# A change to a kernel

A Trainium2 kernel in raw Bass for eight cores. Each change is traced through the code before it is run; then its result is given, and at the end why.

## The inputs

From the reference program:

~~~python
kernel_name = 'mk_seq_postln_d1_jaxref_1024_9fe1a7'
~~~

The reference program's inputs, by name, type and shape, before any split over the cores:

~~~text
L0_attn_x: float32 [8, 4096, 1024]
L0_attn_Wq: float32 [1024, 1024]
L0_attn_bq: float32 [1024]
L0_attn_Wk: float32 [1024, 1024]
L0_attn_bk: float32 [1024]
L0_attn_Wv: float32 [1024, 1024]
L0_attn_bv: float32 [1024]
L0_attn_Wo: float32 [1024, 1024]
L0_attn_bo: float32 [1024]
L0_ffn_wqkv: float32 [2, 1024, 1536]
L0_ffn_q_scale: float32 [2, 64]
L0_ffn_k_scale: float32 [2, 64]
L0_ffn_wo: float32 [2, 512, 1024]
L0_ffn_ln_g: float32 [2, 1024]
L0_ffn_ln_b: float32 [2, 1024]
L0_ffn_w1: float32 [2, 1024, 5460]
L0_ffn_b1: float32 [2, 5460]
L0_ffn_w2: float32 [2, 2730, 1024]
L0_ffn_b2: float32 [2, 1024]
~~~

## The kernel

This version passes the check below. Parts that the changes do not touch are left out, as marked.

~~~python
import numpy as np
import ml_dtypes
import concourse.bass as bass
import concourse.mybir as mybir
from concourse.bass_utils import run_bass_kernel_spmd
F32 = mybir.dt.float32
BF16 = mybir.dt.bfloat16
AF = mybir.ActivationFunctionType
ALU = mybir.AluOpType
AX = mybir.AxisListType
NCORE = 8
D = 1024
# ... lines 13 to 15 left out
def build_nc():
    nc = bass.Bass("TRN2", target_bir_lowering=False)
    def inp(name, shape, dt=F32):
        return nc.dram_tensor(name, list(shape), dt, kind="ExternalInput").ap()
# ... lines 20 to 28 left out
    ffn_h = {}
    for l in (0, 1):
        ffn_h[l] = dict(
            wqkv=inp(f"wqkv{l}", (D, 1536)), wof=inp(f"wof{l}", (512, D)),
            w1=inp(f"w1_{l}", (D, 5460)), w2=inp(f"w2_{l}", (2730, D)),
            b1a=inp(f"b1a{l}", (128, 22)), b1g=inp(f"b1g{l}", (128, 22)),
# ... lines 35 to 41 left out
    PS = nc.alloc_psum_tensor("PS", [128, 4096], F32)
    PSH = PS[:].bitcast(BF16)
    sba = nc.alloc_sbuf_tensor
    IDBF = sba("IDBF", [128, 128], BF16)
    MTRI = sba("MTRI", [128, 128], BF16)
    ONEBB = sba("ONEBB", [128, 128], BF16)
# ... lines 48 to 51 left out
    SM = {}
    for l in (0, 1):
        SM[l] = dict(
            b1a=sba(f"B1A{l}", [128, 22], F32), b1g=sba(f"B1G{l}", [128, 22], F32),
# ... lines 56 to 64 left out
    def nxt(name, shape, dt, at=None):
        offi = cur[0] if at is None else at
        t = nc.alloc_sbuf_tensor_at(name, list(shape), dt, offset=offi)
        if at is None:
            nb = shape[1] * (2 if dt == BF16 else 4)
            cur[0] = offi + (nb + 31) // 32 * 32
        return t
# ... lines 72 to 76 left out
    QV = [nxt(f"QV{i}", (128, 4096), BF16) for i in (0, 1)]
    KV = [nxt(f"KV{i}", (128, 4096), BF16) for i in (0, 1)]
# ... lines 79 to 86 left out
    BQR = nxt("BQR", (128, D), F32)
    BKR = nxt("BKR", (128, D), F32)
    assert cur[0] < LIMIT, f"S1 region overflow {cur[0]}"
    cur[0] = R0
    WQKV = nxt("WQKV", (128, 8 * 1536), BF16)
    WOF = nxt("WOF", (128, 4 * 1024), BF16)
    HT = [nxt(f"HT{i}", (128, 4096), BF16) for i in (0, 1)]
    QF = nxt("QF", (128, 2048), F32)
    KF = nxt("KF", (128, 2048), F32)
    QR = nxt("QR", (128, 2048), BF16)
    KR = nxt("KR", (128, 2048), BF16)
    VRA = nxt("VRA", (128, 2048), BF16)
    VRB = nxt("VRB", (128, 2048), BF16)
    QHB = nxt("QHB", (128, 2048), BF16)
    KHB = nxt("KHB", (128, 2048), BF16)
    QT2 = [nxt(f"QT2_{i}", (128, 2048), BF16) for i in (0, 1)]
# ... lines 103 to 109 stand in the diff
    QSC = nxt("QSC", (128, 64), F32)
    KSC = nxt("KSC", (128, 64), F32)
    T1Q = nxt("T1Q", (128, 2048), BF16)
    T2Q = nxt("T2Q", (128, 2048), BF16)
    T1K = nxt("T1K", (128, 2048), BF16)
    T2K = nxt("T2K", (128, 2048), BF16)
    raw0 = cur[0]
    PX = [nxt(f"PX{i}", (128, 1024), BF16) for i in range(4)]
    OW = nxt("OW", (128, 2048), BF16)
    OT = nxt("OT", (128, 2048), BF16)
    XRW = nxt("XRW", (128, 4096), F32)
    TRW = [nxt(f"TRW{i}", (128, 2048), F32, at=raw0 + 8192 * i) for i in range(4)]
    assert cur[0] < LIMIT, f"F1 region overflow {cur[0]}"
    cur[0] = R0
    W1S = nxt("W1S", (128, 8 * 5460), BF16)
    W2S = nxt("W2S", (128, 22 * 1024), BF16)
    ACTB = nxt("ACTB", (128, 22 * 512), BF16)
    H2B = nxt("H2B", (128, 4096), BF16)
    XC = nxt("XC", (128, 4096), F32)
# ... lines 129 to 139 left out
    def sem(name):
        return nc.semaphore(name).__enter__()
    def col3(h, a, b):
        return h.rearrange("(m p) t -> p m t", p=128)[:, :, a:b]
    ld_s = sem("ld_small"); ld_c = sem("ld_consts"); ones_set = sem("ones_set")
    wq_in = sem("wq_in"); wk_in = sem("wk_in"); wv_in = sem("wv_in"); wo_in = sem("wo_in")
    x_in = [sem(f"x_in{i}") for i in (0, 1)]; xr_in = sem("xr_in")
    fl_mm = sem("unit_mm"); fl_ev = sem("unit_drained")
    s_mm = sem("s_mm"); p_exp = sem("p_exp"); pv_mm = sem("pv_mm")
    arcp = sem("arcp"); atok = sem("atok"); rb_ok = sem("rb_ok"); r2_ok = sem("r2_ok")
    mu2 = sem("mu2"); ln_rs = sem("ln_rs"); x1_ap = sem("x1_ap"); x1_out = sem("x1_out")
    stage_end = sem("stage_end")
# ... lines 152 to 184 left out
    def s1_pe(pe):
        pe.wait_ge(ld_c, 32)
        pe.wait_ge(ones_set, 2)
        def unit_mm(kind, q, i, mc):
            n, bank, free = UNIT[(kind, q, i)]
            if mc == 0:
                if kind == "qk" and i == 0:
                    pe.wait_ge(x_in[q % 2], 16 * (q // 2 + 1))
# ... lines 193 to 208 left out
            o = PS[:, 1024 * bank:1024 * bank + 512]
# ... lines 210 to 219 left out
            else:
                lhs = ONEBB[:]
# ... lines 222 to 225 left out
        def idle_mm(p, qb, i, mc):
# ... lines 227 to 229 left out
            pe.matmul(PS[:, 1024 * bank:1024 * bank + 512], WQ[:, 0:128], WQ[:, 0:512],
                      start=True, stop=True)
        def transposes(T):
# ... lines 233 to 235 left out
            for qs in range(4):
                m = pe.transpose(PSH[:, 2048 * bank + qs * 128:2048 * bank + qs * 128 + 128],
                                 ATOK[T % 2][:, qs * 128:qs * 128 + 128], IDBF[:])
            m.then_inc(fl_mm, 1)
        def scores(p, qb, kc):
            c0 = 2048 + (kc % 2) * 1024
            for g in range(2):
                m = pe.matmul(PS[:, c0 + g * 512:c0 + g * 512 + 512],
                              KV[p % 2][64 * g:64 * g + 64, kc * 128:kc * 128 + 128],
                              QV[p % 2][64 * g:64 * g + 64, qb * 512:qb * 512 + 512],
                              start=True, stop=True, tile_position=(64 * g, 0))
            m.then_inc(s_mm, 1)
        def pv(B):
# ... lines 249 to 253 left out
            for g in range(2):
                ab = 512 + 1024 * g
                for qs in range(4):
                    m = pe.matmul(PS[:, ab + qs * 65:ab + qs * 65 + 65],
# ... lines 258 to 261 left out
        def block(p, qb, kc):
            B = 256 * p + 32 * qb + kc
# ... lines 264 to 299 left out
        for kind in ("sm", "sq"):
            for mc in range(8):
                unit_mm(kind, 7, 0, mc)
    def s1_dve(v):
        v.memset(ONEBB[:], 1.0).then_inc(ones_set, 1)
# ... lines 305 to 308 left out
        def evac(kind, q, i):
            n, bank, _ = UNIT[(kind, q, i)]
            o = PS[:, 1024 * bank:1024 * bank + 512]
            v.wait_ge(fl_mm, n + 1)
            if kind == "qk":
                dst, bias = ((QV, BQR), (KV, BKR))[i // 8]
                tau, nh = (i % 8) // 2, i % 2
                v.tensor_tensor(dst[q % 2][:, tau * 1024 + nh * 512:tau * 1024 + nh * 512 + 512],
                                o, bias[:, nh * 512:nh * 512 + 512], ALU.add).then_inc(fl_ev, 1)
            elif kind == "vt":
                d = VVT[q % 2][:].rearrange("p (g t k r) -> p t g k r", g=2, t=4, k=8,
                                            r=65)[:, :, :, i, 0:64]
                v.tensor_scalar(d, o.rearrange("p (t g d) -> p t g d", t=4, g=2),
                                BVT[:, i:i + 1], None, ALU.add).then_inc(fl_ev, 1)
            elif kind == "tp":
                up = UNS[(i // 8) % 2]
                for g in range(2):
                    for par in range(2):
                        s = PSH[64 * g:64 * g + 64, 2048 * bank:2048 * bank + 512].rearrange(
                            "p (t k r) -> p k t r", k=8, r=2)[:, :, :, par]
                        t0 = g * 256 + (i % 8) * 32
                        d = up[64 * par:64 * par + 64, :].rearrange(
                            "p (k t) -> p k t", t=512)[:, :, t0:t0 + 32]
                        m = v.tensor_copy(d, s)
                m.then_inc(fl_ev, 1)
            elif kind == "wo":
# ... lines 335 to 337 left out
                v.scalar_tensor_tensor(r, o, BOT[:, i:i + 1], r, ALU.add,
                                       ALU.add).then_inc(fl_ev, 1)
                v.wait_ge(fl_ev, n + 1)
                v.tensor_copy(RB[:, i * 512:i * 512 + 512], r).then_inc(rb_ok, 1)
            elif kind == "sm":
                v.tensor_scalar(MU[:], o, 1.0 / D, None, ALU.mult).then_inc(fl_ev, 1)
                for mc in range(8):
                    rb = RB[:, mc * 512:mc * 512 + 512]
                    m = v.tensor_tensor(rb, rb, rb, ALU.mult)
                m.then_inc(r2_ok, 1)
                v.wait_ge(fl_ev, n + 1)
                v.tensor_tensor(RS[:], MU[:], MU[:], ALU.mult).then_inc(mu2, 1)
            elif kind == "sq":
                v.wait_ge(mu2, q + 1)
                v.scalar_tensor_tensor(RS[:], o, 1.0 / D, RS[:], ALU.mult,
                                       ALU.subtract).then_inc(fl_ev, 1)
        def normalise(T):
            v.wait_ge(pv_mm, 32 * (T + 1))
            for g in range(2):
                ab = 512 + 1024 * g
                acc = PS[:, ab:ab + 260].rearrange("p (q e) -> p q e", e=65)
                v.reciprocal(NMX[:, 4 * g:4 * g + 4].rearrange("p (q e) -> p q e", e=1),
                             acc[:, :, 64:65]).then_inc(arcp, 1)
            for g in range(2):
                ab = 512 + 1024 * g
                acc = PS[:, ab:ab + 260].rearrange("p (q e) -> p q e", e=65)
                v.wait_ge(arcp, 2 * T + g + 1)
                m = v.tensor_tensor(
# ... lines 366 to 368 left out
                    .broadcast_to([128, 4, 64]), ALU.mult)
            m.then_inc(atok, 1)
        def apply(q, mc):
# ... lines 372 to 377 left out
            v.tensor_tensor(r, r, RS[:], ALU.mult).then_inc(x1_ap, 1)
# ... lines 379 to 401 left out
        for mc in range(8):
            apply(7, mc)
    def s1_act(a):
        def rstd(q):
            a.wait_ge(fl_ev, place("sq", q, 0) + 1)
            a.activation(RS[:], RS[:], AF.Ln, bias=EPS).then_inc(ln_rs, 1)
# ... lines 408 to 410 left out
        for B in range(2048):
# ... lines 412 to 414 left out
            c0 = 2048 + (B % 2) * 1024
# ... lines 416 to 418 left out
            a.activation(P4[B % 4][:], PS[:, c0:c0 + 1024], AF.Exp,
                         scale=1.0 / 1024.0).then_inc(p_exp, 1)
        rstd(7)
    def s1_pool(g):
        for t, s in ((IDBF, identf_h), (MTRI, mtri_h)):
            g.dma_start(t[:], s).then_inc(ld_c, 16)
        def load_x(q):
            g.dma_start(XPT[q % 2][:].rearrange("p (m t) -> p m t", t=512),
                        col3(xP_h, 512 * q, 512 * q + 512)).then_inc(x_in[q % 2], 16)
# ... lines 428 to 436 left out
    def s1_sp(s):
        for t, h in ((BQR, bqr_h), (BKR, bkr_h), (BVT, bvT_h), (BOT, boT_h)):
            s.dma_start(t[:], h).then_inc(ld_s, 16)
        for l in (0, 1):
            for k2 in ("b1a", "b1g", "b2T", "lngT", "lnbT"):
                s.dma_start(SM[l][k2][:], ffn_h[l][k2]).then_inc(ld_s, 16)
        for q in range(8):
            if q > 0:
                s.wait_ge(x1_out, 16 * 8 * q)
            s.dma_start(RT[:].rearrange("p (m t) -> p m t", t=512),
                        col3(xT_h, 512 * q, 512 * q + 512)).then_inc(xr_in, 16)
            for mc in range(8):
                s.wait_ge(x1_ap, 2 * (8 * q + mc) + 2)
                s.dma_start(xS["xA"][mc * 128:mc * 128 + 128, 512 * q:512 * q + 512],
                            RT[:, mc * 512:mc * 512 + 512]).then_inc(x1_out, 16)
# ... lines 452 to 458 stand in the diff
    rot_u = sem("rot_products"); rot_add = sem("rot_sums"); scl = sem("qk_scaled")
    p1_mm = sem("scores_for_max"); p1_mx = sem("max_taken"); mxc = sem("max_combined")
    diag_ok = sem("diag_ready"); f_s = sem("scores_t"); f_exp = sem("f_exp")
    sel = sem("masked"); f_pv = sem("f_pv"); f_orcp = sem("f_orcp"); f_onrm = sem("f_onrm")
    f_wo = sem("f_wo"); f_res = sem("f_res"); xr2_in = sem("xr2_in"); x2_out = sem("x2_out")
    def nblk(W, b):
        l, w = divmod(W, 8)
        return 156 * l + (4 * (b // 5) + min(b % 5, 4) if w == 0 else 16 + 20 * (w - 1) + b)
    def nmax(n, jj):
        l, r = divmod(n, 32)
        return 156 * l + (4 * r + max(0, jj - 1) if r < 4 else 16 + 5 * (r - 4) + jj)
    def big_unit(W, b):
        w = W % 8
        if b < 4 and w < 7:
# ... lines 473 to 489 left out
    def lead_units(l):
        W = 8 * l
        return ([("k", W, t) for t in range(4)] + [("q", W, t) for t in range(4)]
                + [("v", W, t) for t in range(4)] + [("k", W + 1, t) for t in range(4)]
                + [("tk", W, hp) for hp in range(4)] + [("tq", W, hp) for hp in range(4)])
    def tail_units(l):
        W = 8 * l + 7
        return [("ot", W, hp) for hp in range(4)] + [("wo", W, ct) for ct in range(8)]
# ... lines 498 to 501 left out
        bank, eng = f_pos[0] % 2, "v" if u[0] == "wo" else "a"
# ... lines 503 to 516 left out
    def f1_pe(pe, l, x_in, x_out):
        def unit(u):
# ... lines 519 to 525 left out
            if kind in ("q", "k", "v"):
                if i == 0:
                    if kind == "k":
                        pe.wait_ge(ht_in[W % 2], 32 * (W // 2 + 1))
                    if W % 8 == 0:
                        pe.wait_ge(wqkv_in, 16 * (l + 1))
                        pe.wait_ge(ht0, l + 1)
                nh = "qkv".index(kind)
                for mc in range(8):
                    m = pe.matmul(PS[:, c:c + 512],
# ... lines 536 to 539 left out
            elif kind in ("tk", "tq"):
# ... lines 541 to 543 left out
                for tt in range(4):
                    m = pe.transpose(PSH[:, 2 * c + tt * 128:2 * c + tt * 128 + 128],
                                     hb[:, tt * 512 + i * 128:tt * 512 + i * 128 + 128], IDBF[:])
                m.then_inc(a_mm, 1)
            elif kind == "ot":
                pe.wait_ge(f_onrm, 4 * W + i + 1)
                for tt in range(4):
                    m = pe.transpose(PSH[:, 2 * c + tt * 128:2 * c + tt * 128 + 128],
                                     OW[:, tt * 512 + i * 128:tt * 512 + i * 128 + 128], IDBF[:])
                m.then_inc(a_mm, 1)
            else:
# ... lines 555 to 558 left out
                for nch in range(4):
                    m = pe.matmul(PS[:, c:c + 512],
# ... lines 561 to 564 left out
        def for_max(n, jj):
            W, hp = divmod(n, 4)
# ... lines 567 to 569 left out
            if jj == (1 if w == 0 else 0):
                pe.wait_ge(a_ev, FU[("tq", W, hp)][0] + 1)
# ... lines 572 to 580 left out
            for a, (q, qt, k, k0, kn, at) in enumerate(parts):
                for g in range(2):
                    c = 512 + 512 * g + at * 128
                    m = pe.matmul(PS[:, c:c + 128 * kn],
                                  q[64 * g:64 * g + 64,
                                    hp * 512 + qt * 128:hp * 512 + qt * 128 + 128],
                                  k[64 * g:64 * g + 64,
                                    hp * 512 + k0 * 128:hp * 512 + (k0 + kn) * 128],
                                  start=(a == 0), stop=(a == len(parts) - 1 and jj < 4),
                                  tile_position=(64 * g, 0))
            if jj == 4:
                for g in range(2):
                    m = pe.matmul(PS[:, 512 + 512 * g:1024 + 512 * g].rearrange(
                                      "p (t k) -> p t k", k=128), IDBF[:],
                                  MTRI[:].rearrange("p (o k) -> p o k", o=1)
                                  .broadcast_to([128, 4, 128]), start=False, stop=True)
            m.then_inc(p1_mm, 1)
        def scores_t(W, b):
            w, hp, j = W % 8, b // 5, b % 5
            if w == 0 and j == 4:
                return
            B = nblk(W, b)
            if B > 0:
                pe.wait_ge(f_exp, B)
            qw, kw, kp = QT2[W % 2], KT2[W % 3], KT2[(W - 1) % 3]
            parts = [(kp, j - 1, 0, j)] if w > 0 and j > 0 else []
            if j < 4:
                parts.append((kw, j, j, 4 - j))
            for a, (k, kt, q0, qn) in enumerate(parts):
                for g in range(2):
                    c = 1536 + 512 * g + q0 * 128
                    pe.matmul(PS[:, c:c + 128 * qn],
                              k[64 * g:64 * g + 64, hp * 512 + kt * 128:hp * 512 + kt * 128 + 128],
                              qw[64 * g:64 * g + 64,
                                 hp * 512 + q0 * 128:hp * 512 + (q0 + qn) * 128],
# ... lines 616 to 625 stand in the diff
            if w == 0 and j == 4:
                return
            B = nblk(W, b)
            pe.wait_ge(sel, B + 1)
            if j == 0:
                if hp == 0:
                    pe.wait_ge(vones, l + 1)
                if 4 * W + hp > 0:
                    pe.wait_ge(f_onrm, 4 * W + hp)
            for g in range(2):
                for qt in range(j if w == 0 else 0, 4):
                    vw, kt = (VRING[W % 3], j) if qt >= j else (VRING[(W - 1) % 3], j - 1)
                    vo = kt * 520 + (2 * hp + g) * 65
                    oc = 2560 + 512 * g + 65 * qt
                    m = pe.matmul(PS[:, oc:oc + 65],
# ... lines 641 to 663 left out
    def f1_dve(v, l, x_in, x_out):
# ... lines 665 to 667 left out
        def tables(T1, T2, cs, ss, sc, f):
            (s_lo, s_hi), (t_lo, t_hi) = halves(ss), halves(T2)
            b = sc[:].rearrange("p (o d) -> p o d", o=1)
            v.scalar_tensor_tensor(T1[:].rearrange("p (t d) -> p t d", d=64),
                                   cs[:].rearrange("p (t d) -> p t d", d=64), f,
                                   b.broadcast_to([128, 32, 64]), ALU.mult, ALU.mult)
            v.scalar_tensor_tensor(t_lo, s_lo, -f, b[:, :, 32:64].broadcast_to([128, 32, 32]),
                                   ALU.mult, ALU.mult)
            v.scalar_tensor_tensor(t_hi, s_hi, f, b[:, :, 0:32].broadcast_to([128, 32, 32]),
                                   ALU.mult, ALU.mult).then_inc(tb_t, 1)
        def square_sum(W, which, tt):
            n = 8 * W + 4 * which + tt
            c0 = 32 * which + 8 * tt
            v.wait_ge(sq_ok, n + 1)
            v.reduce_sum(STATC[:, c0:c0 + 8].rearrange("p (g o) -> p g o", o=1),
                         SQ[n % 4][:].rearrange("p (g d) -> p g d", d=64),
                         axis=AX.X).then_inc(ss_ok, 1)
        def inverse_norm(W, which):
            n, c0 = 2 * W + which, 32 * which
            v.wait_ge(n_ac, 2 * n + 2)
            v.tensor_scalar(STATC[:, c0:c0 + 32], STATC[:, c0:c0 + 32], 1e-12, None,
                            ALU.max).then_inc(n_cl, 1)
            v.wait_ge(n_cl, n + 1)
            v.reciprocal(INB[:, c0:c0 + 32], STATC[:, c0:c0 + 32]).then_inc(inb_ok, 1)
        def scale(W, which, tt):
            hb = (KHB, QHB)[which][:, 512 * tt:512 * tt + 512].rearrange("p (g d) -> p g d", d=64)
            c0 = 32 * which + 8 * tt
# ... lines 695 to 698 left out
            v.tensor_tensor(hb, hb, INB[:, c0:c0 + 8].rearrange("p (g o) -> p g o", o=1)
                            .broadcast_to([128, 8, 64]), ALU.mult).then_inc(scl, 1)
        def take_max(n, jj):
            W, hp = divmod(n, 4)
# ... lines 703 to 705 left out
            v.wait_ge(p1_mm, nmax(n, jj) + 1)
            if jj < 4:
                k = 128 * jj if w == 0 else 512
                s0 = 128 * (4 - jj) if w == 0 else 0
                v.reduce_max(MXA[:].rearrange("p (g t) -> p g t", t=4)[:, :, jj:jj + 1],
                             PS[:, 512:1536].rearrange("p (g k) -> p g k", g=2)[:, :, s0:s0 + k],
                             axis=AX.X, negate=True).then_inc(p1_mx, 1)
                return
            v.reduce_max(MXB[:].rearrange("p (g o) -> p g o", o=1),
                         PS[:, 512:1536].rearrange("p (g k) -> p g k", k=128),
                         axis=AX.X, negate=True).then_inc(p1_mx, 1)
            v.wait_ge(p1_mx, nmax(n, 4) + 1)
            t0 = 1 if w == 0 else 0
            ma = MXA[:].rearrange("p (g t) -> p g t", t=4)[:, :, t0:4]
# ... lines 720 to 729 stand in the diff
            if hp == 0 and W % 8 > 0:
                v.wait_ge(a_mm, FU[("ot", W - 1, 3)][0] + 1)
            for g in range(2):
                acc = PS[:, 2560 + 512 * g:2820 + 512 * g].rearrange("p (q e) -> p q e", e=65)
                v.reciprocal(NMX[:, 4 * g:4 * g + 4].rearrange("p (q e) -> p q e", e=1),
                             acc[:, :, 64:65]).then_inc(f_orcp, 1)
            for g in range(2):
                acc = PS[:, 2560 + 512 * g:2820 + 512 * g].rearrange("p (q e) -> p q e", e=65)
                v.wait_ge(f_orcp, 2 * n + g + 1)
                h = 64 * (2 * hp + g)
                m = v.tensor_tensor(
                    OW[:].rearrange("p (q c) -> p q c", c=512)[:, :, h:h + 64], acc[:, :, 0:64],
                    NMX[:, 4 * g:4 * g + 4].rearrange("p (q e) -> p q e", e=1)
                    .broadcast_to([128, 4, 64]), ALU.mult)
            m.then_inc(f_onrm, 1)
        def residual(W, ct):
            n, bank, _ = FU[("wo", W, ct)]
            r = XRW[:, ct * 512:ct * 512 + 512]
            v.wait_ge(f_wo, n + 1)
            if ct == 0:
                v.wait_ge(xr2_in, 16 * (W + 1))
            v.tensor_tensor(r, PS[:, UB[bank]:UB[bank] + 512], r, ALU.add).then_inc(f_res, 1)
# ... lines 752 to 757 stand in the diff
        for tt in range(4):
            square_sum(W0, 0, tt)
        tables(T1Q, T2Q, TRW[0], TRW[1], QSC, 8.0)
        inverse_norm(W0, 0)
        for tt in range(4):
            square_sum(W0, 1, tt)
        inverse_norm(W0, 1)
        for which in (0, 1):
            for tt in range(4):
                scale(W0, which, tt)
        for tt in range(4):
            square_sum(W0 + 1, 0, tt)
        for jj in range(5):
            take_max(32 * l, jj)
# ... lines 772 to 800 left out
        for ct in range(8):
            residual(8 * l + 7, ct)
    def f1_act(a, l, x_in, x_out):
        def drain(u):
# ... lines 805 to 810 left out
            if kind in ("q", "k"):
# ... lines 812 to 817 left out
                a.activation(SQ[s % 4][:], PS[:, c:c + 512], AF.Square).then_inc(sq_ok, 1)
                a.copy(xf[:, 512 * i:512 * i + 512], PS[:, c:c + 512]).then_inc(a_ev, 1)
            elif kind == "v":
                d = VRING[W % 3][:, i * 520:i * 520 + 520].rearrange(
                    "p (h r) -> p h r", r=65)[:, :, 0:64]
                a.copy(d, PS[:, c:c + 512].rearrange("p (h d) -> p h d", d=64)).then_inc(a_ev, 1)
# ... lines 824 to 829 left out
        def norm(W, which):
            n, c0 = 2 * W + which, 32 * which
            a.wait_ge(ss_ok, 8 * W + 4 * which + 4)
            a.activation(STATC[:, c0:c0 + 32], STATC[:, c0:c0 + 32], AF.Ln).then_inc(n_ac, 1)
            a.wait_ge(n_ac, 2 * n + 1)
            a.activation(STATC[:, c0:c0 + 32], STATC[:, c0:c0 + 32], AF.Exp,
                         scale=0.5).then_inc(n_ac, 1)
        def exps(W, b):
# ... lines 838 to 840 left out
            B = nblk(W, b)
            c0 = 128 * j if w == 0 else 0
# ... lines 843 to 845 left out
            a.activation(PX[B % 4][:].rearrange("p (g q) -> p g q", g=2)[:, :, c0:512],
                         PS[:, 1536:2560].rearrange("p (g q) -> p g q", g=2)[:, :, c0:512],
# ... lines 848 to 865 left out
    def f1_pool(g, l, x_in, x_out):
        def load_h(W):
# ... lines 868 to 871 left out
            g.dma_start(ht[:, 0:4, :], col3(x_in, 512 * w, 512 * w + 512)[:, 0:4, :]).then_inc(
                ht_in[W % 2], 16)
            o = 1 if w == 0 else 0
            g.dma_start(ht[:, 4:8, o:512],
                        col3(x_in, 512 * w - 1 + o, 512 * w + 511)[:, 4:8, :]).then_inc(
                ht_in[W % 2], 16)
        def rotate(W, which, half, part):
# ... lines 879 to 887 left out
            if part == 0:
# ... lines 889 to 891 left out
                g.tensor_tensor(u4, x4, t1.broadcast_to([128, 2, 8, 64]),
                                ALU.mult).then_inc(rot_u, 1)
            elif part == 1:
                g.tensor_tensor(v4[:, :, :, 0:32], x4[:, :, :, 32:64],
                                t2[:, :, :, 0:32].broadcast_to([128, 2, 8, 32]),
                                ALU.mult).then_inc(rot_u, 1)
            elif part == 2:
                g.tensor_tensor(v4[:, :, :, 32:64], x4[:, :, :, 0:32],
                                t2[:, :, :, 32:64].broadcast_to([128, 2, 8, 32]),
                                ALU.mult).then_inc(rot_u, 1)
            else:
# ... lines 903 to 905 left out
                g.tensor_tensor(hb[:, s], ur[:, s], vr[:, s], ALU.add).then_inc(rot_add, 1)
        def select(W, b):
# ... lines 908 to 910 left out
            B = nblk(W, b)
# ... lines 912 to 922 left out
        g.dma_start(WQKV[:].rearrange("p (m c) -> p m c", c=1536),
                    ffn_h[l]["wqkv"].rearrange("(m p) c -> p m c", p=128)).then_inc(wqkv_in, 16)
        load_h(8 * l)
        load_h(8 * l + 1)
        g.wait_ge(ht_in[0], 32 * (4 * l + 1))
        g.memset(HT[0][:].rearrange("p (m t) -> p m t", t=512)[:, 4:8, 0:1], 0.0).then_inc(ht0, 1)
        g.dma_start(WOF[:].rearrange("p (m c) -> p m c", c=1024),
                    ffn_h[l]["wof"].rearrange("(m p) c -> p m c", p=128)).then_inc(wof_in, 16)
# ... lines 931 to 947 left out
    def f1_sp(s, l, x_in, x_out):
        f = ffn_h[l]
        for t, h in ((TRW[2], tab_h["ci"]), (TRW[3], tab_h["si"]), (KSC, f["ksrep"]),
                     (TRW[0], tab_h["cs"]), (TRW[1], tab_h["ss"]), (QSC, f["qsrep"])):
            s.dma_start(t[:], h).then_inc(tb_in, 16)
        for w in range(8):
            W = 8 * l + w
            if w > 0:
                s.wait_ge(x2_out, 16 * 8 * W)
            else:
                s.wait_ge(tb_t, 2 * l + 2)
            s.dma_start(XRW[:].rearrange("p (m t) -> p m t", t=512),
                        col3(x_in, 512 * w, 512 * w + 512)).then_inc(xr2_in, 16)
            for ct in range(8):
                s.wait_ge(f_res, 8 * W + ct + 1)
                s.dma_start(x_out[ct * 128:ct * 128 + 128, 512 * w:512 * w + 512],
# ... lines 964 to 969 stand in the diff
    act_ok = sem("act_ok"); w2_mm = sem("w2_mm"); x3_res = sem("x3_res"); y_add = sem("y_add")
    r_in = [sem(f"r_in{i}") for i in range(3)]; r_out = [sem(f"r_out{i}") for i in range(3)]
    a_in = [sem(f"a_in{i}") for i in (0, 1)]
    y_in = [sem(f"y_in{i}") for i in (0, 1)]; y_nrm = sem("y_steps")
    y_out = [sem(f"y_out{i}") for i in (0, 1)]
    STAT, SETS = {}, {}
    def stat_order(C):
        l, c = divmod(C, 8)
        out = []
        if c == 0:
            out += [("ln", C, i) for i in range(8)]
        if l == 1 and c > 0:
            out += [("fl", C - 1, 6), ("fl", C - 1, 7)]
        if c < 7:
            out += [("ln", C + 1, i) for i in range(8)]
        if l == 1:
            out += [("fl", C, i) for i in range(6)]
        if l == 1 and c == 7:
            out += [("fl", C, 6), ("fl", C, 7)]
        return out
    for C in range(16):
        for kind, q, i in stat_order(C):
# ... lines 992 to 998 stand in the diff
                pe.wait_ge(st_ev, SETS[(kind, q)])
            pe.wait_ge(rb2, STAT[(kind, q, i)] + 1)
            pe.matmul(PS[:, 3072:3584], ONEBB[:], RB1[:], start=(i == 0), stop=(i == 7))
# ... lines 1002 to 1037 stand in the diff
            stat("ln", 8 * l, i)
        for C in range(8 * l, 8 * l + 8):
            c = C % 8
            for j in range(22):
                up(C, j)
                if l == 1 and c > 0 and j < 2:
                    stat("fl", C - 1, 6 + j)
                if c < 7 and 10 <= j < 18:
                    stat("ln", C + 1, j - 10)
            for ct in range(8):
                down(C, ct)
                if l == 1 and ct >= 2:
                    stat("fl", C, ct - 2)
        if l == 1:
            stat("fl", 15, 6)
            stat("fl", 15, 7)
    def f2_dve(v, l, x_in, x_out):
        def moments(kind, q):
            mu, rs = (MU2, RS2) if kind == "ln" else (MUF, RSF)
            n = SETS[(kind, q)]
            v.wait_ge(st_mm, STAT[(kind, q, 7)] + 1)
            v.tensor_scalar(mu[:], PS[:, 3072:3584], 1.0 / D, None, ALU.mult).then_inc(st_m2, 1)
            v.wait_ge(st_m2, 2 * n + 1)
            v.tensor_tensor(rs[:], mu[:], mu[:], ALU.mult).then_inc(st_m2, 1)
            v.wait_ge(st_m2, 2 * n + 2)
            v.scalar_tensor_tensor(rs[:], PS[:, 3584:4096], 1.0 / D, rs[:], ALU.mult,
                                   ALU.subtract).then_inc(st_ev, 1)
        def apply(C, h):
            n = 8 * C + 2 * h
            x2 = XC[:, 1024 * h:1024 * h + 1024].rearrange("p (m t) -> p m t", t=512)
            if h == 0:
                v.wait_ge(st_ac, 2 * SETS[("ln", C)] + 2)
            for k, (t, op) in enumerate(((MU2, ALU.subtract), (RS2, ALU.mult))):
                if k == 1:
                    v.wait_ge(xn, n + 1)
                v.tensor_tensor(x2, x2, t[:].rearrange("p (o t) -> p o t", o=1)
                                .broadcast_to([128, 2, 512]), op).then_inc(xn, 1)
            v.wait_ge(xn, n + 2)
            for mc in (2 * h, 2 * h + 1):
                m = v.tensor_scalar(H2B[:, mc * 512:mc * 512 + 512], XC[:, mc * 512:mc * 512 + 512],
                                    SM[l]["lngT"][:, mc:mc + 1], SM[l]["lnbT"][:, mc:mc + 1],
                                    ALU.mult, ALU.add)
            if h == 3:
                m.then_inc(h2, 1)
        def gate(C, j):
            M = rows(j)
            c0 = 512 * (j % 2)
            v.wait_ge(gelu, 22 * C + j + 1)
            if j == 0 and C > 0:
                v.wait_ge(w2_mm, 8 * C)
            v.scalar_tensor_tensor(
                ACTB[0:M, j * 512:j * 512 + 512], PS[0:M, c0:c0 + 512], SM[l]["b1a"][0:M, j:j + 1],
                GTMP[j % 2][0:M, :], ALU.add, ALU.mult).then_inc(act_ok, 1)
        def residual(C, ct):
            k = 8 * C + ct
            r = R[k % 3]
            c0 = 2048 + 512 * (ct % 2)
            v.wait_ge(w2_mm, k + 1)
            v.wait_ge(r_in[k % 3], 16 * (k // 3 + 1))
            v.scalar_tensor_tensor(r[:], PS[:, c0:c0 + 512], SM[l]["b2T"][:, ct:ct + 1], r[:],
                                   ALU.add, ALU.add).then_inc(x3_res, 1)
            if l == 1:
                v.wait_ge(a_in[k % 2], 16 * ((k - 64) // 2 + 1))
                v.wait_ge(x3_res, k + 1)
                v.tensor_tensor(r[:], r[:], XA[k % 2][:], ALU.add).then_inc(y_add, 1)
        def last_apply(C, i):
            k = 8 * (C - 8) + i
            y = Y[k % 2]
            if i == 0:
                v.wait_ge(st_ac, 2 * SETS[("fl", C)] + 2)
            v.wait_ge(y_in[k % 2], 16 * (k // 2 + 1))
            v.tensor_tensor(y[:], y[:], MUF[:], ALU.subtract).then_inc(y_nrm, 1)
# ... lines 1110 to 1115 stand in the diff
        for C in range(8 * l, 8 * l + 8):
            c = C % 8
            for j in range(22):
                gate(C, j)
                if l == 1 and c > 1 and j < 8:
                    last_apply(C - 2, j)
                if l == 1 and c > 0 and j == 8:
                    moments("fl", C - 1)
                if c < 7 and j == 18:
                    moments("ln", C + 1)
            for ct in range(8):
                residual(C, ct)
                if c < 7 and ct < 4:
                    apply(C + 1, ct)
# ... lines 1130 to 1133 left out
            for i in range(8):
                last_apply(15, i)
    def f2_act(a, l, x_in, x_out):
        def rstd(kind, q):
            n, rs = SETS[(kind, q)], RS2 if kind == "ln" else RSF
            a.wait_ge(st_ev, n + 1)
            a.activation(rs[:], rs[:], AF.Ln, bias=EPS).then_inc(st_ac, 1)
            a.wait_ge(st_ac, 2 * n + 1)
            a.activation(rs[:], rs[:], AF.Exp, scale=-0.5).then_inc(st_ac, 1)
        rstd("ln", 8 * l)
        for C in range(8 * l, 8 * l + 8):
            c = C % 8
            for j in range(22):
                M = rows(j)
# ... lines 1148 to 1156 stand in the diff
                rstd("ln", C + 1)
        if l == 1:
            rstd("fl", 15)
    def f2_pool(g, l, x_in, x_out):
# ... lines 1161 to 1173 stand in the diff
                src = XC[:, 512 * i:512 * i + 512]
                if i == 0:
                    g.wait_ge(xc_in, 32 * (q + 1))
                    if q % 8 == 0:
                        g.wait_ge(xc0, l + 1)
            else:
                src = R[(8 * q + i) % 3][:]
                g.wait_ge(y_add, 8 * (q - 8) + i + 1)
            if n > 0:
                g.wait_ge(st_mm, n)
# ... lines 1184 to 1205 stand in the diff
                s.wait_ge(r_out[k % 3], 16 * (k // 3))
            if l == 1 and k >= 64 + 3:
                s.wait_ge(rb2, STAT[("fl", (k - 3) // 8, (k - 3) % 8)] + 1)
            s.dma_start(R[k % 3][:], x_in[ct * 128:ct * 128 + 128,
                                          512 * c:512 * c + 512]).then_inc(r_in[k % 3], 16)
            if l == 1:
                if k >= 66:
                    s.wait_ge(y_add, k - 65)
                s.dma_start(XA[k % 2][:], xS["xA"][ct * 128:ct * 128 + 128,
                                                   512 * c:512 * c + 512]).then_inc(a_in[k % 2], 16)
        def store_r(C, ct):
            k, c = 8 * C + ct, C % 8
            if l == 1:
                s.wait_ge(y_add, k - 63)
            else:
                s.wait_ge(x3_res, k + 1)
            s.dma_start(x_out[ct * 128:ct * 128 + 128, 512 * c:512 * c + 512],
                        R[k % 3][:]).then_inc(r_out[k % 3], 16)
        def load_y(C, i):
            k, c = 8 * (C - 8) + i, C % 8
            if i == 0:
                for q in range(3):
                    n = (8 * C + 7 - q) // 3 + 1
                    s.wait_ge(r_out[(8 * C + 7 - q) % 3], 16 * n)
            if k >= 2:
                s.wait_ge(y_out[k % 2], 16 * (k // 2))
            s.dma_start(Y[k % 2][:], x_out[i * 128:i * 128 + 128,
                                           512 * c:512 * c + 512]).then_inc(y_in[k % 2], 16)
        def store_y(C, i):
            k, c = 8 * (C - 8) + i, C % 8
            s.wait_ge(y_nrm, 2 * k + 2)
            s.dma_start(out_h[i * 128:i * 128 + 128, 512 * c:512 * c + 512],
                        Y[k % 2][:]).then_inc(y_out[k % 2], 16)
# ... lines 1239 to 1246 stand in the diff
                for i in range(8):
                    store_y(C - 2, i)
                    if i < 6:
                        load_y(C - 2, i + 2)
            for ct in range(8):
                if ct < 6:
                    load_r(C, ct + 2)
                store_r(C, ct)
            if l == 1 and 0 < c < 7:
                load_y(C - 1, 0)
                load_y(C - 1, 1)
        if l == 1:
            load_y(14, 0)
            load_y(14, 1)
# ... lines 1261 to 1336 left out
    power = (t - L // 2) / float(WINDOW // 2)
    scale = base[None, :] ** power[:, None]
    scale = np.concatenate([scale, scale], -1)
    cos, sin = np.cos(freqs), np.sin(freqs)
    def arr(x):
        return np.ascontiguousarray(
            x.astype(np.float32).reshape(32, 128, 64).transpose(1, 0, 2)
            .reshape(128, 2048))
    tabs = dict(cs=arr(cos * scale), ss=arr(sin * scale),
                ci=arr(cos / scale), si=arr(sin / scale))
    identf = np.eye(128, dtype=np.float32)
    mtri = np.triu(np.ones((128, 128), np.float32), k=1) * np.float32(NEG)
    return tabs, identf, mtri
def _colmajor8(v):
# ... lines 1351 to 1357 stand in the diff
           L0_ffn_wqkv, L0_ffn_q_scale, L0_ffn_k_scale, L0_ffn_wo,
           L0_ffn_ln_g, L0_ffn_ln_b, L0_ffn_w1, L0_ffn_b1, L0_ffn_w2,
           L0_ffn_b2):
    f32 = np.float32
    x = np.asarray(L0_attn_x, f32)
    tabs, identf, mtri = _host_consts()
    common = dict(
        wq=np.ascontiguousarray(np.asarray(L0_attn_Wq, f32)),
        wk=np.ascontiguousarray(np.asarray(L0_attn_Wk, f32)),
        wv=np.ascontiguousarray(np.asarray(L0_attn_Wv, f32)),
        woa=np.ascontiguousarray(np.asarray(L0_attn_Wo, f32)),
        bqr=np.tile(np.asarray(L0_attn_bq, f32).reshape(1, D), (128, 1)),
        bkr=np.tile(np.asarray(L0_attn_bk, f32).reshape(1, D), (128, 1)),
        bvT=_colmajor8(np.asarray(L0_attn_bv, f32)),
# ... lines 1372 to 1376 left out
    for l in (0, 1):
# ... lines 1378 to 1383 left out
        common[f"b1g{l}"] = _b1cols(b1[2730:])
# ... lines 1385 to 1402 left out
~~~

## The check

Each version is built for the chip and then run in the instruction-level simulator with its race detector on. The run must end, and the outputs must be finite and agree with the reference within bounds. A version can fail by a data race, a semaphore race, a deadlock, NaN or inf, wrong values, a read of memory that it has not written, or a refusal by the build. The simulator fills memory that was never written with NaN and refuses most reads of bytes that still belong to an earlier tile.

## Change 1, to the kernel above

~~~diff
--- before.py
+++ after.py
@@ -103,7 +103,8 @@
     KT2 = [nxt(f"KT2_{i}", (128, 2048), BF16) for i in range(3)]
     VRING = [nxt(f"VRING{i}", (128, 4 * 520), BF16) for i in range(3)]
     SQ = [nxt(f"SQ{i}", (128, 512), BF16) for i in range(4)]
-    DIAG = [nxt(f"DIAG{i}", (128, 1024), BF16) for i in (0, 1)]
+    DIAG = [nxt(f"DIAG{i}", (128, 512), BF16) for i in (0, 1)]
+    ID64 = nxt("ID64", (128, 64), BF16)
     INB = nxt("INB", (128, 64), F32)
     MXA = nxt("MXA", (128, 8), F32)
     MXB = nxt("MXB", (128, 8), F32)
@@ -452,7 +453,7 @@
         s.wait_ge(x1_out, 16 * 64)
     wqkv_in = sem("wqkv_in"); wof_in = sem("wof_in")
     tb_in = sem("tables_in"); tb_t = sem("tb_t")
-    ht_in = [sem(f"ht_in{i}") for i in (0, 1)]; ht0 = sem("ht_column0"); vones = sem("vones")
+    ht_in = [sem(f"ht_in{i}") for i in (0, 1)]; ht0 = sem("ht_column0"); vones = sem("vones"); id64 = sem("id64")
     a_mm = sem("unit_for_act"); a_ev = sem("unit_drained_by_act")
     sq_ok = sem("squares"); ss_ok = sem("square_sums"); n_ac = sem("norms")
     n_cl = sem("norms_clamped"); inb_ok = sem("inverse_norms")
@@ -616,10 +617,13 @@
                               start=(a == 0), stop=False, tile_position=(64 * g, 0))
             if j == 0:
                 pe.wait_ge(diag_ok, 4 * W + hp + 1)
-            c0 = 128 * j if w == 0 else 0
-            for g in range(2):
-                m = pe.matmul(PS[:, 1536 + 512 * g + c0:2048 + 512 * g], ONEBB[:],
-                              DIAG[hp % 2][:, 512 * g + c0:512 * g + 512], start=False, stop=True)
+            t0 = j if w == 0 else 0
+            for g, h in ((0, 0), (1, 1), (1, 0), (0, 1)):
+                o = PS[:, 1536 + 512 * g:2048 + 512 * g].rearrange("p (t h k) -> p t h k", h=2, k=64)
+                r = DIAG[hp % 2][64 * h:64 * h + 64, 256 * g:256 * g + 256].rearrange(
+                    "p (t k) -> p t k", k=64)
+                m = pe.matmul(o[:, t0:4, h, :], ONEBB[64 * h:64 * h + 64, :], r[:, t0:4, :],
+                              start=False, stop=(g != h), tile_position=(64 * h, 0))
             m.then_inc(f_s, 1)
         def values(W, b):
             w, hp, j = W % 8, b // 5, b % 5
@@ -720,10 +724,10 @@
             mb = MXB[:].rearrange("p (g t) -> p g t", t=4)[:, :, t0:4]
             v.tensor_tensor(mb, mb, ma, ALU.min).then_inc(mxc, 1)
             v.wait_ge(mxc, n + 1)
-            v.tensor_tensor(DIAG[hp % 2][:].rearrange("p (g k) -> p g k", k=128),
-                            IDBF[:].rearrange("p (o k) -> p o k", o=1).broadcast_to([128, 8, 128]),
+            v.tensor_tensor(DIAG[hp % 2][:].rearrange("p (g k) -> p g k", k=64),
+                            ID64[:].rearrange("p (o k) -> p o k", o=1).broadcast_to([128, 8, 64]),
                             MXB[:].rearrange("p (g o) -> p g o", o=1)
-                            .broadcast_to([128, 8, 128]), ALU.mult).then_inc(diag_ok, 1)
+                            .broadcast_to([128, 8, 64]), ALU.mult).then_inc(diag_ok, 1)
         def normalise(W, hp):
             n = 4 * W + hp
             v.wait_ge(f_pv, nblk(W, 5 * hp + (3 if W % 8 == 0 else 4)) + 1)
@@ -752,6 +756,8 @@
         for i in range(3):
             m = v.memset(VRING[i][:].rearrange("p (b r) -> p b r", r=65)[:, :, 64:65], 1.0)
         m.then_inc(vones, 1)
+        v.tensor_tensor(ID64[:], IDBF[:, 0:64], IDBF[:, 64:128], ALU.add).then_inc(id64, 1)
+        v.wait_ge(id64, l + 1)
         v.wait_ge(tb_in, 16 * 6 * (l + 1))
         tables(T1K, T2K, TRW[2], TRW[3], KSC, 1.0)
         W0 = 8 * l
@@ -964,6 +970,7 @@
                             XRW[:, ct * 512:ct * 512 + 512]).then_inc(x2_out, 16)
         s.wait_ge(x2_out, 16 * 64 * (l + 1))
     w1_in = [sem(f"w1_in{i}") for i in range(6)]; w2_in = sem("w2_in")
+    w2_pad = sem("w2_pad"); act_pad = sem("act_pad")
     xc0 = sem("xc_column0"); xc_in = sem("xc_in"); rb1 = sem("stat_cast"); rb2 = sem("stat_tile"); st_mm = sem("stat_mm")
     st_ev = sem("stats_drained"); st_m2 = sem("stats_mean2"); st_ac = sem("stats_rstd")
     xn = sem("ln_steps"); h2 = sem("h2_ready"); w1_mm = sem("w1_mm"); gelu = sem("gelu")
@@ -992,7 +999,7 @@
             STAT[(kind, q, i)] = len(STAT)
             SETS.setdefault((kind, q), len(SETS))
     def rows(j):
-        return 128 if j < 21 else 42
+        return 128 if j < 20 else 106 if j == 20 else 64
     def f2_pe(pe, l, x_in, x_out):
         def stat(kind, q, i):
             if i == 0 and SETS[(kind, q)] > 0:
@@ -1002,36 +1009,41 @@
             pe.matmul(PS[:, 3584:4096], ONEBB[:], RB2[:], start=(i == 0),
                       stop=(i == 7)).then_inc(st_mm, 1)
         def up(C, j):
-            M = rows(j)
             if j == 0:
                 pe.wait_ge(h2, C + 1)
             if C % 8 == 0 and j % 4 == 0:
-                pe.wait_ge(w1_in[j // 4], 32 * (l + 1))
+                pe.wait_ge(w1_in[j // 4], (32 if j < 20 else 48) * (l + 1))
             if C > 0 or j >= 2:
                 pe.wait_ge(act_ok, 22 * C + j - 1)
             c0 = 512 * (j % 2)
             for mc in range(8):
-                wa = mc * 5460 + 128 * j
                 r = H2B[:, mc * 512:mc * 512 + 512]
-                pe.matmul(PS[0:M, c0:c0 + 512], W1S[:, wa:wa + M], r,
+                if j == 21:
+                    wa = mc * 5460 + 5332
+                    m = pe.matmul(PS[:, c0:c0 + 512], W1S[:, wa:wa + 128], r,
+                                  start=(mc == 0), stop=(mc == 7))
+                    continue
+                wg = mc * 5460 + 128 * j
+                pe.matmul(PS[:, c0:c0 + 512], W1S[:, wg + 2666:wg + 2794], r,
                           start=(mc == 0), stop=(mc == 7))
-                m = pe.matmul(PS[0:M, 1024 + c0:1536 + c0], W1S[:, wa + 2730:wa + 2730 + M], r,
+                m = pe.matmul(PS[:, 1024 + c0:1536 + c0], W1S[:, wg:wg + 128], r,
                               start=(mc == 0), stop=(mc == 7))
             m.then_inc(w1_mm, 1)
         def down(C, ct):
             k = 8 * C + ct
             if ct == 0:
-                pe.wait_ge(act_ok, 22 * (C + 1))
+                pe.wait_ge(act_ok, 22 * C + 21)
                 if C % 8 == 0:
                     pe.wait_ge(w2_in, 16 * 22 * (l + 1))
             if k >= 2:
                 pe.wait_ge(x3_res, k - 1)
             c0 = 2048 + 512 * (ct % 2)
             for jn in range(22):
-                M = rows(jn)
+                if ct == 0 and jn == 21:
+                    pe.wait_ge(act_ok, 22 * C + 22)
                 m = pe.matmul(PS[:, c0:c0 + 512],
-                              W2S[0:M, jn * 1024 + ct * 128:jn * 1024 + ct * 128 + 128],
-                              ACTB[0:M, jn * 512:jn * 512 + 512], start=(jn == 0),
+                              W2S[:, jn * 1024 + ct * 128:jn * 1024 + ct * 128 + 128],
+                              ACTB[:, jn * 512:jn * 512 + 512], start=(jn == 0),
                               stop=(jn == 21))
             m.then_inc(w2_mm, 1)
         for i in range(8):
@@ -1110,6 +1122,9 @@
             v.wait_ge(y_nrm, 2 * k + 1)
             v.tensor_tensor(y[:], y[:], RSF[:], ALU.mult).then_inc(y_nrm, 1)
         v.memset(XC[:].rearrange("p (m t) -> p m t", t=512)[:, 4:8, 0:1], 0.0).then_inc(xc0, 1)
+        v.memset(W2S[:, 20 * 1024:22 * 1024], 0.0).then_inc(w2_pad, 1)
+        v.memset(ACTB[:, 20 * 512:22 * 512], 0.0).then_inc(act_pad, 1)
+        v.wait_ge(act_pad, l + 1)
         moments("ln", 8 * l)
         for h in range(4):
             apply(8 * l, h)
@@ -1148,9 +1163,10 @@
                 a.wait_ge(w1_mm, 22 * C + j + 1)
                 if C > 0 or j >= 2:
                     a.wait_ge(act_ok, 22 * C + j - 1)
+                p0, c0 = (0, 1024) if j < 21 else (64, 0)
                 a.activation(GTMP[j % 2][0:M, :],
-                             PS[0:M, 1024 + 512 * (j % 2):1536 + 512 * (j % 2)], AF.Gelu,
-                             bias=SM[l]["b1g"][0:M, j:j + 1]).then_inc(gelu, 1)
+                             PS[p0:p0 + M, c0 + 512 * (j % 2):c0 + 512 * (j % 2) + 512], AF.Gelu,
+                             bias=SM[l]["b1g"][p0:p0 + M, j:j + 1]).then_inc(gelu, 1)
             if l == 1 and c > 0:
                 rstd("fl", C - 1)
             if c < 7:
@@ -1161,13 +1177,16 @@
         w1s = W1S[:].rearrange("p (m c) -> p m c", c=5460)
         w1d = ffn_h[l]["w1"].rearrange("(m p) c -> p m c", p=128)
         for i in range(6):
-            for o in (0, 2730):
-                c0, c1 = o + 512 * i, o + min(512 * i + 512, 2730)
-                g.dma_start(w1s[:, :, c0:c1], w1d[:, :, c0:c1]).then_inc(w1_in[i], 16)
+            a0, a1, g1 = 512 * i, min(512 * i + 512, 2730), min(512 * i + 512, 2666)
+            g.dma_start(w1s[:, :, 2666 + a0:2666 + a1], w1d[:, :, a0:a1]).then_inc(w1_in[i], 16)
+            g.dma_start(w1s[:, :, a0:g1], w1d[:, :, 2730 + a0:2730 + g1]).then_inc(w1_in[i], 16)
+        g.dma_start(w1s[:, :, 5396:5460], w1d[:, :, 5396:5460]).then_inc(w1_in[5], 16)
         for jn in range(22):
-            r0, r1 = 128 * jn, min(2730, 128 * jn + 128)
-            g.dma_start(W2S[0:r1 - r0, jn * 1024:jn * 1024 + 1024],
-                        ffn_h[l]["w2"][r0:r1, :]).then_inc(w2_in, 16)
+            r0 = 128 * jn if jn < 21 else 2666
+            if jn == 20:
+                g.wait_ge(w2_pad, l + 1)
+            g.dma_start(W2S[0:rows(jn), jn * 1024:jn * 1024 + 1024],
+                        ffn_h[l]["w2"][r0:r0 + rows(jn), :]).then_inc(w2_in, 16)
         def stat_tile(kind, q, i):
             n = STAT[(kind, q, i)]
             if kind == "ln":
@@ -1184,22 +1203,25 @@
             g.tensor_copy(RB1[:], src).then_inc(rb1, 1)
             g.wait_ge(rb1, n + 1)
             g.tensor_tensor(RB2[:], RB1[:], RB1[:], ALU.mult).then_inc(rb2, 1)
+        def load_xc(C):
+            c = C % 8
+            xc = XC[:].rearrange("p (m t) -> p m t", t=512)
+            g.wait_ge(h2, C)
+            g.dma_start(xc[:, 0:4, :], col3(x_in, 512 * c, 512 * c + 512)[:, 0:4, :]).then_inc(
+                xc_in, 16)
+            g.dma_start(xc[:, 4:8, :], col3(x_in, 512 * c - 1, 512 * c + 511)[:, 4:8, :]).then_inc(
+                xc_in, 16)
         for C in range(8 * l, 8 * l + 8):
             for kind, q, i in stat_order(C):
+                if kind == "ln" and q > C and i == 0:
+                    load_xc(q)
                 stat_tile(kind, q, i)
     def f2_sp(s, l, x_in, x_out):
         def load_xc(C):
-            c = C % 8
             xc = XC[:].rearrange("p (m t) -> p m t", t=512)
-            o = 1 if c == 0 else 0
-            if c == 0:
-                s.wait_ge(xc0, l + 1)
-            else:
-                s.wait_ge(h2, C)
-            s.dma_start(xc[:, 0:4, :], col3(x_in, 512 * c, 512 * c + 512)[:, 0:4, :]).then_inc(
-                xc_in, 16)
-            s.dma_start(xc[:, 4:8, o:512],
-                        col3(x_in, 512 * c - 1 + o, 512 * c + 511)[:, 4:8, :]).then_inc(xc_in, 16)
+            s.wait_ge(xc0, l + 1)
+            s.dma_start(xc[:, 0:4, :], col3(x_in, 0, 512)[:, 0:4, :]).then_inc(xc_in, 16)
+            s.dma_start(xc[:, 4:8, 1:512], col3(x_in, 0, 511)[:, 4:8, :]).then_inc(xc_in, 16)
         def load_r(C, ct):
             k, c = 8 * C + ct, C % 8
             if k >= 3:
@@ -1239,8 +1261,6 @@
         load_xc(8 * l)
         for C in range(8 * l, 8 * l + 8):
             c = C % 8
-            if c < 7:
-                load_xc(C + 1)
             for ct in range(2):
                 load_r(C, ct)
             if l == 1 and c > 1:
@@ -1351,7 +1371,9 @@
     return np.ascontiguousarray(v.reshape(8, 128).T.astype(np.float32))
 def _b1cols(v):
     w = np.zeros(22 * 128, np.float32)
-    w[:2730] = v
+    w[:2666] = v[:2666]
+    w[2688:2752] = v[2666:]
+    w[2752:] = v[2666:]
     return np.ascontiguousarray(w.reshape(22, 128).T)
 def kernel(L0_attn_x, L0_attn_Wq, L0_attn_bq, L0_attn_Wk, L0_attn_bk,
            L0_attn_Wv, L0_attn_bv, L0_attn_Wo, L0_attn_bo,
~~~

### Trace

1. The hunks, in order.
- `DIAG` halves to 512 columns; `ID64` [128, 64] BF16 and semaphore `id64` are new.
- `scores_t` replaces two K=128 matmuls by four K=64 ones, into banks 3 and 4 (PS 1536:2560).
- `take_max` builds 64-wide diagonals; `f1_dve` builds `ID64`.
- `w2_pad` and `act_pad` are new; `rows` becomes 128 / 106 / 64.
- `up` and `down` use full partitions and a new W1S column layout; j=21 packs value and gate in one matmul.
- `f2_dve` zeroes tails of W2S and ACTB; Gelu reads PS[64:128] at j=21; the W1 and W2 loads change.
- `load_xc` for later C moves from SP to Pool; `_b1cols` is repacked.

2. Do the diagonals hold the right numbers? `ID64` = IDBF[:, 0:64] + IDBF[:, 64:128], so ID64[p, k] is 1 for p=k and p=64+k. DIAG[p, g, t, k] is then MXB[p, 4g+t] at those places. Ones on rows 64h..64h+63 sum column k to MXB[64h+k]. The output `o[:, t0:4, h, :]` is query 64h+k of tile t, which is right. For w=0, j=3, both sides are [.., 1, 64]; for j=0 they are [.., 4, 64]. `v.wait_ge(id64, l + 1)` closes the same-engine read after write. IDBF was loaded a stage earlier; the stage-boundary lines are left out.

3. Do the accumulate flags work? At w>0, j=1, the first part (q0=0, qn=1) has start=True and clears the bank; the second (q0=1, qn=3) overwrites. All 512 columns are then set, and the start=False matmuls add. Each bank ends with a stop=True matmul: bank 4 by (1,0), bank 3 by (0,1).

4. Which row tile writes which bank? The scores loop ends with g=0 at `tile_position=(0, 0)` into bank 3, then g=1 at (64, 0) into bank 4. The order `((0, 0), (1, 1), (1, 0), (0, 1))` of (g, h) gives:
- (0,0): row tile 0, bank 3
- (1,1): row tile 64, bank 4
- (1,0): row tile 0, bank 4
- (0,1): row tile 64, bank 3

The old final matmuls used K=128 and occupied all rows. The printed score matmuls give each bank a single row tile. Here bank 4 takes row tile 64 and then row tile 0 back to back, on all four quadrants.

5. Does anything order (1,1) before (1,0)? No wait stands between the four; only the last carries `.then_inc(f_s, 1)`. The Trainium skill's tensor engine page says matmuls in distinct row groups run concurrently, starting about 4 ns apart, and complete in program order. For t0=0 each streams 256 columns. (1,0) can begin once (0,0) frees row tile 0, while (1,1), begun slightly later, is still writing bank 4. The Trainium skill's PSUM page says different row tiles may not access one bank at the same time, that software must synchronise them, and that such writes into one bank and quadrant raise a collision. Disjoint columns (h=1 against h=0) do not help, because the rule goes by bank and quadrant.

6. What of bank 3? (0,1) on row tile 64 follows (1,0), whose start needed row tile 0 free of (0,0). That pair is less exposed, though its drain is not explicitly waited for. The bank 4 pair has no such separation. Completion order does not keep the accesses apart. This is an open finding.

7. Is the W1 layout consistent? W1S holds gate 0:2666, value at 2666:5396, gate tail at 5396:5460. j=0 reads value at 2666:2794 and gate at 0:128, from chunk 0. j=20 has wg offset 2560: value 5226:5354, gate 2560:2688. Gate columns 2666:2688 are loaded value columns 0:22, and rows 106..127 are never consumed. j=21 reads 5332:5460, giving value tail in rows 0..63 and gate tail in 64..127. Chunk 5 has three DMAs, matching `48 * (l + 1)` at j=20.

8. Are j=21's reads right? Gelu takes PS[64:128, 512:1024] with bias b1g[64:128, 21], writing GTMP[1][0:64]; partition starts 64 and 0 are quadrant starts. `w[2752:] = v[2666:]` supplies that bias, and `w[2688:2752]` supplies b1a rows 0..63. `gate` reads the same bank only after `gelu`. The next j=1 `up` waits `act_ok` at 22(C+1), so gate 21 has finished.

9. Are the pads defined before full-partition `down`? W2S columns 20480:22528 are zeroed, and Pool waits `w2_pad` before jn=20. W2 rows are 2560:2666 and 2666:2730. PE waits all 22 loads. ACTB pads precede the gates through `act_pad`; gates write only rows 0..105 and 0..63. `down` waits 22C+21 first, then 22C+22 before jn=21 at ct=0. Columns 0..20 are therefore ready, and gate 21 writes disjoint bytes.

10. Can the moved load deadlock or race? Pool at C=0 finishes ln 0, then `load_xc(1)` waits h2≥1, set by apply(0, 3), which needs only earlier statistics. It then waits xc_in≥64. At C=6, `load_xc(7)` waits h2≥7, reached during C=5's residual loop. Pool's previous XC reads were waited through `rb1`, and h2 covers DVE. SP supplies the first 32 of each layer and Pool issues the next load only after that count, so `xc_in` is unambiguous. The `xc0` wait stays in SP's first load.

11. Space: DIAG frees 2048 bytes per partition and ID64 takes 128, so F1 shrinks.

12. Weighing: arithmetic, pads, counts and the moved load close. What remains is bank 4 written by row tiles 64 and 0 with nothing between them, in every scores block. If it is flagged, it is met first, in F1 of layer 0. Uncertainty lies in whether the check models row-tile overlap; without that, the values would agree. The forecast is a PSUM bank conflict.

Verdict before the run: it fails with a data race (chance of passing: 40 in 100).

### Result

The version failed with a data race.

~~~text
PsumBankConflict: PSUM bank conflict (core 0): PE WRITE(PS) and the earlier PE WRITE(PS) both use PSUM bank 4, partitions 0-31, and nothing orders them: the earlier instruction is PE instruction #23364 and engine PE is only synchronized with PE instructions through #23360. PSUM collision: two Tensor Engine matmuls from different row tiles (stationary operands at SBUF partitions 64 and 0, tiling mode 64x128) write the same PSUM bank quadrant (partitions 0-127 and 0-127) without ordering. The PE array runs different row tiles of one tiling mode concurrently; on trn2 this is NRT error 1004 (PSUM_COLLISION) at 4 or more fp32 columns per matmul and silently wrong sums at 1-2 columns.
Prior Instruction I-26075 :  PE Matmult out=[dt.float32@PS_set+2112:[[4096, 128], [128, 4], [1, 64]]] in=[dt.bfloat16@DIAG0_93_set+33024:[[512, 64], [1, 256]], dt.bfloat16@ONEBB_set+8192:[[128, 64], [1, 128]]] start_tensor_calc=False stop_tensor_calc=False tile_size=(64, 128) tile_position=(64, 0) 
Current Instruction I-26076 :  PE Matmult out=[dt.float32@PS_set+2048:[[4096, 128], [128, 4], [1, 64]]] in=[dt.bfloat16@DIAG0_93_set+256:[[512, 64], [1, 256]], dt.bfloat16@ONEBB_set:[[128, 64], [1, 128]]] start_tensor_calc=False stop_tensor_calc=True tile_size=(64, 128) tile_position=(0, 0) 
~~~

## Trying a fix

Steps 4 and 5 found it: prior I-26075 is (1,1), row tile 64, bank 4; current I-26076 is (1,0), row tile 0, same bank. Step 6's bank 3 pair, (0,0) then (0,1), has the same slip. One completion wait between the two pairs must order both.

~~~diff
--- before.py
+++ after.py
@@ -461,4 +461,5 @@
     p1_mm = sem("scores_for_max"); p1_mx = sem("max_taken"); mxc = sem("max_combined")
     diag_ok = sem("diag_ready"); f_s = sem("scores_t"); f_exp = sem("f_exp")
+    dg_mm = sem("diag_pair")
     sel = sem("masked"); f_pv = sem("f_pv"); f_orcp = sem("f_orcp"); f_onrm = sem("f_onrm")
     f_wo = sem("f_wo"); f_res = sem("f_res"); xr2_in = sem("xr2_in"); x2_out = sem("x2_out")
@@ -620,4 +621,6 @@
             t0 = j if w == 0 else 0
             for g, h in ((0, 0), (1, 1), (1, 0), (0, 1)):
+                if (g, h) == (1, 0):
+                    pe.wait_ge(dg_mm, B + 1)
                 o = PS[:, 1536 + 512 * g:2048 + 512 * g].rearrange("p (t h k) -> p t h k", h=2, k=64)
                 r = DIAG[hp % 2][64 * h:64 * h + 64, 256 * g:256 * g + 256].rearrange(
@@ -625,4 +628,6 @@
                 m = pe.matmul(o[:, t0:4, h, :], ONEBB[64 * h:64 * h + 64, :], r[:, t0:4, :],
                               start=False, stop=(g != h), tile_position=(64 * h, 0))
+                if (g, h) == (1, 1):
+                    m.then_inc(dg_mm, 1)
             m.then_inc(f_s, 1)
         def values(W, b):
~~~

The increment rides on (1,1), and PE waits for it before (1,0). Matmuls complete in order, so (0,0) is covered too and bank 3 closes with bank 4. Each block adds one count, in the order of nblk, 156 per layer, so B + 1 is exact. The next block already waits on f_exp. One semaphore is added. The main risk is a fault in F2 that the first stop hid; its counts and layout recount well. Chance of passing: 84 in 100.

The patched version stopped with an error in the simulator.

~~~text
RuntimeError: Attempt to update semaphore #168 xc_in in software dma but it must start at 0 and instead its value is 32
~~~

### A second try, on top of the first

The run shows the bank conflict gone: the first patch held, and a fault it had hidden now stops the run in F2. The message says a software DMA tried to update `xc_in`, which must start at 0 for it but held 32. SP's first `load_xc(8 * l)` issues two transfers, each adding 16 to `xc_in`: that is the 32. Change 1 moved the later loads to Pool, whose DMAs are software-generated, and left them on the same semaphore. Step 10 checked only that its counts were unambiguous. The repair has to give Pool's loads their own semaphore. It gains 32 per load, seven loads a layer, so column block q waits for 32 * (q - l) on it; each layer's first block waits for 32 * (l + 1) on `xc_in`. The other printed loads of F2's Pool use semaphores that only Pool's transfers raise.

~~~diff
--- before.py
+++ after.py
@@ -976,5 +976,5 @@
         s.wait_ge(x2_out, 16 * 64 * (l + 1))
     w1_in = [sem(f"w1_in{i}") for i in range(6)]; w2_in = sem("w2_in")
-    w2_pad = sem("w2_pad"); act_pad = sem("act_pad")
+    w2_pad = sem("w2_pad"); act_pad = sem("act_pad"); xc_nx = sem("xc_next")
     xc0 = sem("xc_column0"); xc_in = sem("xc_in"); rb1 = sem("stat_cast"); rb2 = sem("stat_tile"); st_mm = sem("stat_mm")
     st_ev = sem("stats_drained"); st_m2 = sem("stats_mean2"); st_ac = sem("stats_rstd")
@@ -1198,7 +1198,9 @@
                 src = XC[:, 512 * i:512 * i + 512]
                 if i == 0:
-                    g.wait_ge(xc_in, 32 * (q + 1))
                     if q % 8 == 0:
+                        g.wait_ge(xc_in, 32 * (l + 1))
                         g.wait_ge(xc0, l + 1)
+                    else:
+                        g.wait_ge(xc_nx, 32 * (q - l))
             else:
                 src = R[(8 * q + i) % 3][:]
@@ -1214,7 +1216,7 @@
             g.wait_ge(h2, C)
             g.dma_start(xc[:, 0:4, :], col3(x_in, 512 * c, 512 * c + 512)[:, 0:4, :]).then_inc(
-                xc_in, 16)
+                xc_nx, 16)
             g.dma_start(xc[:, 4:8, :], col3(x_in, 512 * c - 1, 512 * c + 511)[:, 4:8, :]).then_inc(
-                xc_in, 16)
+                xc_nx, 16)
         for C in range(8 * l, 8 * l + 8):
             for kind, q, i in stat_order(C):
~~~

SP alone now raises `xc_in`, to 32 and then 64; Pool alone raises `xc_nx`, from 0. For q = 1 the wait is for 32, for q = 7 for 224, and for q = 9 for 256, the eighth Pool load. Each load is waited for before the next is issued, so the counts stay unambiguous. The risks are a wait on `xc_in` in a left-out line and a further fault later in F2; the printed pads, banks and counts close. Chance of passing: 86 in 100.

The patched version passed the check.

The run confirms both patches together, in the check and not on a chip. They cure both faults. PE gives up the overlap of (1, 1) with (1, 0); the bank 3 order was never tested alone. That each block adds its count in `nblk` order rests on left-out calls of `scores_t`.

## Why change 1 failed

The deciding rule is in the first message and on the PSUM page that step 5 cites: different row tiles may not write one bank at once, and software must order them. Interleaved 64-column strips do not help, because the rule goes by bank and quadrant. Before the change, one K=128 matmul per bank used all rows, so neither bank took a second 64-row tile. A chip would be harmed: the PSUM page reports error 1004 for such writes at 4 or more columns, and each of the two named matmuls writes 256.

The second rule is in the second message: a semaphore that a software DMA updates must start at 0. The Trainium skill's DMA page likewise asks for a dedicated semaphore that is 0 at its first DMA use. Before the change SP issued every load on `xc_in`, so Pool's software DMAs never touched it.

The trace in hindsight. The forecast was right about the first stop. Step 5 decided it, with the order listed in step 4. The result settles step 12's doubt whether row-tile overlap is modelled. Step 12 was wrong to count the moved load as closed: the second run stopped on it. Step 10 recounted `xc_in` rightly but did not ask which kind of DMA raises it first, SP's and then Pool's. Recounted: chunk 5 has 3 DMAs, 48; j=20 reads value 5226:5354; `h2` reaches 7 in the residual loop of C=5; DIAG frees 2048 bytes against 128. Step 6 calls the bank 3 pair less exposed on a guess about row tile 0 being free; no run tested that pair, since the first stopped at bank 4 and the patched version orders both. Step 2 leans on left-out stage-boundary lines for IDBF.

To carry over. When a K=128 matmul is split into K=64 row tiles, list row tile and PSUM bank for every matmul in issue order, and look for a wait between any two different row tiles writing one bank and quadrant. Disjoint columns and in-order completion do not replace that wait. When a DMA moves to Pool, check also that its semaphore is still 0 at Pool's first DMA on it, whatever else might have raised it.
